# A change to a kernel

A Trainium2 kernel in raw Bass. Each change is traced through the code before it is run; then its result is given, and at the end why.

## The inputs

From the reference program:

~~~python
kernel_name = 'mk_cond_seq_d1_seqx_r2_4bd396'
~~~

The reference program's inputs, by name, type and shape:

~~~text
x: float32 [8, 1024, 512]
cond_1024: float32 [8, 512]
L0_cond_Wqkv: float32 [512, 1536]
L0_cond_Wproj: float32 [512, 512]
L0_cond_bproj: float32 [512]
L0_cond_W1: float32 [512, 2048]
L0_cond_b1: float32 [2048]
L0_cond_W2: float32 [2048, 512]
L0_cond_b2: float32 [512]
L0_cond_g1: float32 [512]
L0_cond_be1: float32 [512]
L0_cond_g2: float32 [512]
L0_cond_be2: float32 [512]
L0_cond_Wada: float32 [512, 3072]
L0_cond_bada: float32 [3072]
~~~

## The kernel

This version passes the check below. Parts that the changes do not touch are left out, as marked.

~~~python
from contextlib import ExitStack
import concourse.bass as bass
from concourse import mybir
ALU = mybir.AluOpType
ACT = mybir.ActivationFunctionType
AX_X = mybir.AxisListType.X
F32 = mybir.dt.float32
F32R = mybir.dt.float32r
P = 128
EPS = 1e-5
MASKED = -1e30
LOWEST = -3e38
GH = 4
HALF = 512
QUART = 256
# ... lines 16 to 19 left out
ERING = 8
SRING = 2
XB = 512
# ... lines 23 to 30 stand in the diff
Q, K = 0, 1
HIGH = (1, 0)
LOW = (0, 1)
QK_RING = 4
V_RING = 4
TURN_AT, TURN_AFTER = (23, 29, 33, 35), (7, 9, 10, 11)
TURN_AFTER_ALONE = (7, 8, 9, 10)
SPLIT_AT, SPLIT_LAST_AT = {37: 0, 38: 1, 39: 2}, 0
# ... lines 39 to 45 stand in the diff
O_COPY_AT = {10: (0, 0), 16: (0, 1), 0: (1, 2), 2: (1, 3)}
# ... lines 47 to 49 left out
RA = 256
# ... lines 51 to 60 left out
W2_SHIFT, W2_EARLY, W2_EARLY_AT = 4, 2, 36
PIECE_BODY = 13
# ... lines 63 to 72 left out
MAXES = (
# ... lines 74 to 83 left out
NMX = len(MAXES)
# ... lines 85 to 93 left out
assert sorted((qt, part) for chunks, _ in MAXES for qt, part, _, _ in chunks) == \
# ... lines 95 to 100 left out
    return None
# ... lines 102 to 111 stand in the diff
    eng.wait_ge(sem, value)
def build(nc, x, cond, Wqkv, Wproj, bproj, W1, b1, W2, b2, g1, be1, g2, be2, Wada, bada, out):
    B, T, D = x.shape
    H, HD = 16, 32
    F = W1.shape[1]
    KT = D // P
    FT = F // P
    ROWS = B * T
    QK3 = 3 * D
    SCALE = float(HD) ** -0.5
    IPB = H // GH
# ... lines 123 to 131 left out
    qk_dram = nc.dram_tensor("qk_split", (2, IPB, P, 2, ROWS), F32, kind="Internal").ap()
    v_dram = nc.dram_tensor("values", (ROWS, D), F32, kind="Internal").ap()
    o_dram = nc.dram_tensor("attended", (D, ROWS), F32, kind="Internal").ap()
    s_dram = nc.dram_tensor("sums", (H, ROWS), F32, kind="Internal").ap()
    mod_dram = nc.dram_tensor("modulation", (6, B, D), F32, kind="Internal").ap()
    with ExitStack() as keep:
        sems = {}
        def sem(name):
            if name not in sems:
                sems[name] = keep.enter_context(nc.semaphore(name))
            return sems[name]
        def sb(stack, name, shape, dt=F32):
            return stack.enter_context(nc.sbuf_tensor(name, shape, dt))
        def sb_full_low(stack, name, shape):
            with nc.sbuf_tensor(name + "_full", shape, F32) as full:
# ... lines 147 to 150 left out
        ident = sb(keep, "ident", [P, P])
        coef = sb(keep, "coef", [P, 4, B, KT])
        b1c = sb(keep, "b1c", [P, FT])
        gb = sb(keep, "gb", [P, 4, KT])
        power = sb(keep, "power", [P, NXR])
        att = ExitStack()
        wqkv_h = sb(att, "wqkv_h", [P, KT, QK3], F32R)
        wqkv, wqkv_l = sb_full_low(att, "wqkv", [P, KT, QK3])
        xin = sb(att, "xin", [P, NXR, D])
        xm_h = sb(att, "xm_h", [P, KT, XB], F32R)
        xm_l = sb(att, "xm_l", [P, KT, XB], F32R)
        qk_hl = sb(att, "qk_hl", [P, QK_RING, 2, XB])
        vout = sb(att, "vout", [P, V_RING, D])
        with nc.sbuf_tensor("wada", [P, 6, KT, D], F32) as wada:
            pass
        e = sb(att, "e", [P, ERING, GH, QUART])
        qst = sb(att, "qst", [P, 2, GH, HALF], F32R)
# ... lines 168 to 176 stand in the diff
        kst = sb(att, "kst", [P, GH, T + QUART], F32R)
        o_sb = sb(att, "o_sb", [P, 2, HALF])
        mask_q = sb(att, "mask_q", [P, 1, 1, P])
        sT = sb(att, "sT", [P, KT, B])
# ... lines 181 to 188 left out
        psS = psum(att, "psS", [P, GH, HALF])
        psT = psum(att, "psT", [P, 2, HALF])
        psA = psum(att, "psA", [P, 2, HALF])
# ... lines 192 to 234 left out
        qk_stored = [sem(f"qk_stored{s}") for s in range(QK_RING)]
        v_stored = [sem(f"v_stored{s}") for s in range(V_RING)]
        o_stored = [sem(f"o_stored{s}") for s in range(2)]
        A_NLO = A_NQK
# ... lines 239 to 241 left out
        wq_v = Wqkv.rearrange("(k p) n -> p k n", p=P)
        wa_v = Wada.rearrange("(k p) n -> p k n", p=P)
        W2_PIECES = FT // 2
        def w2_at(m):
            return (m + W2_SHIFT) % FT
        def w2_piece(t, n):
            return t[:, w2_at(2 * n):w2_at(2 * n) + 2, :]
        def past(eng, name):
            eng.sem_inc(sem(f"past_{name}"), 1)
        def group(u, ahead):
            i = u * 2 + ahead
            return i // IPB, i % IPB
        def score_bank(s, hp, with_a):
# ... lines 255 to 260 left out
        def ended(u, s, with_a, after_a):
            if s >= 0:
                return (u + AHEAD, item_ended(s)) if with_a and item_ended(s) is not None else None
            return (u - 1 + AHEAD, item_ended(s + BODY_STEPS)) if after_a and item_ended(s + BODY_STEPS) is not None \
                else None
        def item_bank(n, alone):
            return n % 2 if alone and n <= TURN_AFTER_ALONE[0] else 1
        def turn_bank(ia, k, alone):
            return 1 if not alone else 0 if ia > 0 else k % 2
        def key_cols(kt, par):
            c = P * kt + (T if kt < 2 and par else 0)
            return slice(c, c + P)
# ... lines 273 to 284 stand in the diff
                        wait(sp, sem("xn_ready"), ia)
                    else:
                        sp.wait_ge(sem("xm_lo"), ia * KT)
                    past(sp, "sp")
# ... lines 289 to 310 stand in the diff
                sp.wait_ge(sem("o_copied"), i * 4 + n + 1)
                past(sp, "sp")
                cols = bass.ds(b * T + QUART * (3 - n), QUART)
                sp.dma_start(o_dram[bass.ds(hg * P, P), cols], o_sb[:, n % 2, 0:QUART]).then_inc(o_stored[n % 2], 16)
                sp.dma_start(s_dram[bass.ds(hg * GH, GH), cols], o_sb[0:P:HD, n % 2, QUART:2 * QUART])\
                  .then_inc(o_stored[n % 2], 16)
            def load_rows(u, ahead, p, kind, tile, cols, done):
                b, hg = group(u, ahead)
# ... lines 319 to 331 left out
            def load_q(u, ahead, p):
                wait(sp, sem("scores_ready"), u * (2 * BODY_STEPS) + (ahead - 1) * (2 * NCH) + 4 * (LAST_SLOT[p] + 1))
                past(sp, "sp")
                c = QUART * (p % 2)
# ... lines 336 to 343 stand in the diff
                for tile, kind in ((kmx, K), (qmx, Q)):
                    src = qk_dram[kind, hg, :, HIGH[kind]] if isinstance(u, int) else \
                        qk_dram[kind, bass.ds(hg, 1), :, HIGH[kind]].rearrange("a p r -> (a p) r")
                    sp.dma_start(tile[:, ahead % 2, :].bitcast(F32), src[:, bass.ds(b * T, T)])\
                      .then_inc(max_loaded[ahead % 2], 16)
            def load_v(u, ahead):
                b, hg = group(u, ahead)
                for s in range(V_RING):
                    sp.wait_ge(v_stored[s], (b + 1) * (2 * A_NV // V_RING * 16))
                    past(sp, "sp")
                wait(sp, sem("pv_done"), u * BODY_SLOTS + (ahead - 1) * SLOTS)
# ... lines 355 to 383 stand in the diff
                wait(sp, sem("att_ready"), u)
# ... lines 385 to 395 left out
            def load_x_gate(u):
                wait(sp, sem("x1_based"), u)
                load_gate(gate1[:], 2, u, sem("gate1_loaded"))
                for dst, src in ((bias1[:, 0], bproj), (bias2[:, 0], b2)):
                    sp.dma_start(dst, src.partition_broadcast(P)).then_inc(sem("gate1_loaded"), 16)
                wait(sp, sem("turned2"), 2 * u)
                sp.dma_start(xc[:], x_rows[bass.ds(u * RA, RA)].rearrange("(r p) d -> p r d", p=P))\
                  .then_inc(sem("xc_loaded"), 16)
# ... lines 404 to 427 left out
                sp.wait_ge(sem("mod_stored"), 32)
                load_x_gate(0)
                load_gate2(0, 0)
            def w2_load(n):
                sp.dma_start(w2_piece(w2_full, n), w2_v[:, 2 * n:2 * n + 2, :]).then_inc(sem(f"w2_loaded{n}"), 16)
# ... lines 433 to 442 left out
            def body(u, with_a, with_ln, after_a, pieces):
                last = isinstance(u, int) and u == NU - 1
                for s in range(BODY_STEPS):
# ... lines 446 to 460 left out
                    if r in O_STORE_AT:
                        back, n = O_STORE_AT[r]
# ... lines 463 to 469 stand in the diff
                    if s in (1, 2, 3, 4) and s - 1 < pieces:
# ... lines 471 to 484 left out
            body(NU - 2, False, False, False, 4)
# ... lines 486 to 497 stand in the diff
                for par in range(2):
# ... lines 499 to 503 left out
                sp.wait_ge(sem(f"out_stored{par}"), 16 * (NA // 2))
# ... lines 505 to 531 stand in the diff
                    pe.wait_ge(sem("xn_ready"), ia + 1)
                if not alone:
                    pe.wait_ge(sem("a_copied"), (ia - 1) * A_ITEMS + TURN_AFTER[k])
                elif ia > 0 and k == 0:
                    pe.wait_ge(sem("a_copied"), (ia - 1) * A_ITEMS + TURN_AFTER_ALONE[0])
# ... lines 537 to 543 left out
            def a_item(ia, n, first, end, alone, turns):
                bank = item_bank(n, alone)
                if first == 0:
# ... lines 547 to 551 left out
                        pe.wait_ge(sem("a_copied"), ia * A_ITEMS)
                    elif alone and n <= TURN_AFTER_ALONE[0]:
                        pe.wait_ge(sem("a_copied"), ia * A_ITEMS + n - 1)
                    elif turns and n in TURN_AFTER:
                        pe.wait_ge(sem("a_modulated"), (ia + 1) * A_TURNS + TURN_AFTER.index(n) + 1)
                    else:
                        pe.wait_ge(sem("a_copied"), ia * A_ITEMS + n)
                for q in range(first, end):
                    k = q // 3
# ... lines 561 to 573 stand in the diff
                    mm.then_inc(sem("a_formed"), 1)
            def max_item(u, ahead, n):
                i = u * 2 + ahead
                if n == 0:
                    pe.wait_ge(max_loaded[ahead % 2], (u + ahead // 2 + 1) * 32)
                    wait(pe, sem("m_turned"), i)
                wait(pe, sem("max_reduced"), i * NMX + n)
                for qt, part, k0, w, col in placed(MAXES[n][0]):
                    for h in range(GH):
                        rows = slice(HD * h, HD * (h + 1))
                        mm = pe.matmul(psS[:, h, col:col + w], qmx[rows, ahead % 2, qt * P:(qt + 1) * P],
                                       kmx[rows, ahead % 2, k0:k0 + w], start=True, stop=True,
                                       skip_group_check=True)
                mm.then_inc(sem("max_formed"), 1)
            def max_turn(u, ahead):
                pe.wait_ge(sem("max_joined"), u * 2 + ahead + 1)
                pe.transpose(psS[0:GH * KTN, 0, 0:P], mxc[:].rearrange("p s h t -> p (s h t)"), ident[:])\
                  .then_inc(sem("max_turned"), 1)
# ... lines 592 to 669 left out
            def body(u, with_a, with_ln):
                last = isinstance(u, int) and u == NU - 1
                for s in range(BODY_STEPS):
# ... lines 673 to 680 left out
                    at = item_at(s) if with_a else None
                    late = s % 2 == 1 and at is not None and at[1] == 0
                    if at and not late and not ahead:
# ... lines 684 to 691 stand in the diff
# ... lines 692 to 703 left out
# ... lines 704 to 724 stand in the diff
# ... lines 725 to 776 left out
            for m in range(FT - OUT_LAG, FT):
# ... lines 778 to 788 stand in the diff
                ca, cb = (coef[:, w, b, k:k + 1] if isinstance(ia, int) else
                          coef[:, w, bass.ds(b, 1), k] for w in (0, 1))
# ... lines 791 to 803 stand in the diff
                c = s % NCH
                w = CHUNKS[c][3]
                if s % 2 == 0:
                    wait(act, sem("pv_done"), u * BODY_SLOTS + s // 2 - 2)
# ... lines 808 to 811 left out
            def o_copy(u, it, n):
                i = u * 2 + it
                wait(act, o_stored[n % 2], i * 64 + n // 2 * 32)
                act.wait_ge(sem("pv_done"), i * SLOTS + LAST_SLOT[3 - n] + 1)
                act.activation(o_sb[:, n % 2, :], psO, ACT.Copy).then_inc(sem("o_copied"), 1)
            def piece_high(u, q):
                n = (u - PIECE_BODY) * 4 + q
                act.wait_ge(sem(f"w1p_loaded{q}"), (u - PIECE_BODY + 1) * 16)
# ... lines 820 to 828 stand in the diff
                act.wait_ge(sem("m_turned"), u * 2 + ahead + 1)
                past(act, "act")
                act.dma_start(qst[96:97, half].rearrange("a j q -> a (j q)").bitcast(F32),
                              m_row[16 * half:16 * half + 16, :].bitcast(F32)).then_inc(m_loaded[half], 16)
# ... lines 833 to 851 left out
            def body(u, with_a, with_ln, after_a, pieces):
                last = isinstance(u, int) and u == NU - 1
                for s in range(BODY_STEPS):
                    h, r = divmod(s, NCH)
                    exps(u, s, with_a)
                    if r in O_COPY_AT:
# ... lines 858 to 865 stand in the diff
                        a_copy(u + AHEAD, item_ended(s), False)
# ... lines 867 to 870 left out
# ... lines 871 to 890 stand in the diff
# ... lines 891 to 917 left out
# ... lines 918 to 942 stand in the diff
                        dve.tensor_scalar(coef[:, 2 * c + w, :, k], turned[:, scale, k, :], 1.0,
                                          gb[:, 2 * c + w, k:k + 1], ALU.add, ALU.mult).then_inc(sem("coef_step"), 1)
                dve.wait_ge(sem("coef_step"), 2 * KT * (c + 1))
                dve.tensor_tensor(coef[:, 2 * c + 1].rearrange("p b k -> p k b"),
                                  coef[:, 2 * c + 1].rearrange("p b k -> p k b"), turned[:, shift], ALU.add)\
                   .then_inc(sem("coef_ready"), 1)
            def ln_stats(ia, r):
                dve.wait_ge(sem(f"x_loaded{r}"), 16 * (ia + 1))
                dve.bn_stats(stats[:, r], xin[:, r]).then_inc(sem("ln_stats"), 1)
            def ln_aggregate(ia):
                for r in range(NXR):
                    dve.wait_ge(sem("ln_stats"), ia * NXR + r + 1)
                    past(dve, "dve")
                    dve.bn_aggr(aggr[:, r], stats[:, r]).then_inc(sem("ln_aggr"), 1)
                dve.wait_ge(sem("ln_aggr"), ia * NXR + NXR)
                dve.tensor_scalar_add(veps[:], aggr[:, :, 1], EPS).then_inc(sem("ln_veps"), 1)
# ... lines 959 to 966 left out
            def layer_norm(ia):
# ... lines 968 to 973 stand in the diff
                dve.wait_ge(sem("a_modulated"), ia * A_TURNS + k + 1)
                if not (isinstance(ia, int) and ia == 0):
# ... lines 976 to 978 left out
                    else:
                        dve.wait_ge(sem("a_formed"), ia * A_ITEMS)
                high, low = (t[:, k].rearrange("p (r c) -> p r c", c=P) for t in (xm_h, xm_l))
                dve.tensor_copy(high, modulated(ia, k)).then_inc(sem("xm_hi"), 1)
# ... lines 983 to 993 stand in the diff
                chunks, diag = MAXES[n]
                if n == 0:
                    wait(dve, sem("max_joined"), i)
                dve.wait_ge(sem("max_formed"), i * NMX + n + 1)
                if diag is not None:
                    at = psS[:].rearrange("p h (j c) -> p h j c", c=P)[:, :, diag]
                    dve.tensor_tensor(at, at, mask_q[:].to_broadcast([P, GH, len(chunks), P]), ALU.add)\
                       .then_inc(sem("max_masked"), 1)
                    dve.wait_ge(sem("max_masked"), i * len(MASKED_PIECES) + MASKED_PIECES.index(n) + 1)
                for qt, part, _, w, col in placed(chunks):
                    reduce = dve.tensor_reduce(mx[:, part, :, qt], psS[:, :, col:col + w], AX_X, ALU.max)
                reduce.then_inc(sem("max_reduced"), 1)
            def max_join(u, ahead):
                i = u * 2 + ahead
                dve.wait_ge(sem("max_reduced"), i * NMX + NMX)
                first, second = (mx[:, part].rearrange("p h (s t) -> p s h t", s=2) for part in range(2))
                dve.tensor_tensor(mxc[:], first, second, ALU.max).then_inc(sem("max_joined"), 1)
            def max_row(u, ahead):
                i = u * 2 + ahead
                for s in range(2):
                    wait(dve, m_loaded[s], i * 16)
                dve.wait_ge(sem("max_turned"), i + 1)
                dve.tensor_copy(m_row[:], psS[0:GH * KTN, 0, 0:P]).then_inc(sem("m_turned"), 1)
            def body(u, with_a, with_ln, after_a):
                last = isinstance(u, int) and u == NU - 1
                for s in range(BODY_STEPS):
# ... lines 1020 to 1022 left out
                    if r == MAX_TURN_AT and not (last and h == 1):
                        max_row(u, h + 1)
                    if with_a and s == SPLIT_LAST_AT and not (isinstance(u, int) and u == 0):
# ... lines 1026 to 1033 stand in the diff
                    if item:
                        a_high(*item)
                    if with_ln and s in LN_STATS_AT:
                        ln_stats(u + AHEAD + 1, LN_STATS_AT.index(s))
                    if with_ln and s == LN_AGGR_AT:
                        ln_aggregate(u + AHEAD + 1)
# ... lines 1040 to 1080 stand in the diff
            body(NU - AHEAD - 1, True, False, True)
# ... lines 1082 to 1204 left out
        def _(pool):
            pool.memset(ident[:], 0.0).then_inc(sem("pool_set"), 1)
# ... lines 1207 to 1209 left out
            pool.affine_select(out=ident[:], in_=ident[:], compare_op=ALU.not_equal, fill=1.0, base=0,
                               pattern=[[-1, P]], channel_multiplier=1).then_inc(sem("ident_ready"), 1)
# ... lines 1212 to 1228 stand in the diff
                    pool.wait_ge(sem("exp_done"), (u * BODY_STEPS + s) * 2 + 2)
                    past(pool, "pool")
                    at = e[:, s % ERING, :, 0:P]
                    pool.affine_select(out=at, in_=at, compare_op=ALU.is_ge, fill=0.0, base=0,
                                       pattern=[[0, GH], [1, P]], channel_multiplier=-1).then_inc(sem("masked"), 1)
            def add(u, t):
                h, i = divmod(t, SLOTS)
                first, second, to = e[:, 2 * t % ERING], e[:, (2 * t + 1) % ERING], es[:, i % SRING]
# ... lines 1237 to 1257 left out
            def body(u, with_a, with_ln, after_a, pieces):
                for s in range(BODY_STEPS):
# ... lines 1260 to 1269 left out
                    for part in range(2):
                        q = PIECE_AT.get(s - PIECE_LOW_LAG - 2 * part)
# ... lines 1272 to 1283 stand in the diff
            past(pool, "pool")
# ... lines 1285 to 1334 left out
~~~

## The check

Each version is built for the chip and then run in the instruction-level simulator with its race detector on. The run must end, and the outputs must be finite and agree with the reference within bounds. A version can fail by a data race, a semaphore race, a deadlock, NaN or inf, wrong values, a read of memory that it has not written, or a refusal by the build. The simulator fills memory that was never written with NaN and refuses most reads of bytes that still belong to an earlier tile.

## Change 1, to the kernel above

~~~diff
--- before.py
+++ after.py
@@ -23,8 +23,8 @@
 NXR = XB // P
 AHEAD = 3
 A_TURNS = 4
-A_NV, A_NQK = 4, 8
-A_ITEMS = A_NV + A_NQK
+A_NQK, A_NV = 8, 4
+A_ITEMS = A_NQK + A_NV
 A_MM = 12
 A_SHARES = ((6, 0, 6), (2, 8, 2), (6, 0, 6), (1, 5, 1, 5), (2, 8, 2), (5, 1, 5, 1)) * 2
 A_STORE_LAG = 2
@@ -39,7 +39,10 @@
 LOAD_X_AT = (2, 3, 4, 5)
 LN_STATS_AT, LN_AGGR_AT, LN_NORM_AT = (8, 10, 12, 14), 15, (17, 18, 20, 21)
 MAX_AT = {1: (1, 3), 3: (1, 4), 5: (1, 5), 7: (1, 6), 9: (1, 7), 11: (1, 8)} | {15: (2, 0), 17: (2, 1), 19: (2, 2)}
-MAX_FIRST_AT = dict(enumerate([(1, n) for n in range(6)])) | {7: (1, 6), 9: (1, 7), 11: (1, 8)}
+MAX_ALONE_AT = {(1, 5): (0, 0), (1, 6): (0, 1), (1, 7): (0, 2), (1, 8): (0, 3), (1, 9): (0, 4), (1, 10): (0, 5),
+                (2, 0): (0, 6), (2, 1): (0, 7), (2, 3): (0, 8), (2, 6): (1, 0), (2, 8): (1, 1), (2, 10): (1, 2)}
+TURN_ALONE_AT, PLACE_ALONE_AT = (2, 5), (2, 7)
+MOD_FORM_AT, MOD_TURN_AT = 7, 9
 JOIN_AT, MAX_TURN_AT = 12, 13
 PLACE_AT = {15: (1, 1), 1: (0, 0)}
 LOAD_MAX_AT, LOAD_V_AT = 9, 12
@@ -102,10 +105,8 @@
 def item_ended(s):
     at = item_at(s) if s >= 0 else None
     return at[0] if at and at[2] == A_MM and at[1] < A_MM else None
-def max_at(u, h):
-    if isinstance(u, int) and u == 0 and h == 0:
-        return MAX_FIRST_AT | {r: piece for r, piece in MAX_AT.items() if piece[0] == 2}
-    return MAX_AT
+def mod_place(n, half):
+    return (32 * (2 * n + half), 0, 0) if n < 2 else (32 * (n - 2), 1, 256 * half)
 def wait(eng, sem, value):
     if isinstance(value, int) and value <= 0:
         return
@@ -168,9 +169,10 @@
         es = sb(att, "es", [P, SRING, GH, QUART])
         xn_first = es[:].rearrange("p s h q -> p (s h q)").rearrange("p (r d) -> p r d", r=NXR)
         with ExitStack() as setup:
-            bada_sb = sb(setup, "bada_sb", [B, 6, D])
-            mod = sb(setup, "mod", [B, 6, D])
-            csb = sb(setup, "csb", [B, 4, D])
+            bada_sb = sb(setup, "bada_sb", [P, 2, D])
+            mod = sb(setup, "mod", [P, 2, D])
+            csb = sb(setup, "csb", [B, D])
+            silu = sb(setup, "silu", [P, 3, KT * B])
         vst = sb(att, "vst", [P, 2, KTN, GH * HD])
         qmx = sb(att, "qmx", [P, 2, T], F32R)
         kmx = sb(att, "kmx", [P, 2, T], F32R)
@@ -273,12 +275,9 @@
         block = keep.enter_context(nc.Block())
         @block.sync
         def _(sp):
-            sp.dma_start(csb[:, 0], cond).then_inc(sem("cond_loaded"), 16)
-            sp.dma_start(bada_sb[:], bada.rearrange("(n d) -> n d", n=6).partition_broadcast(B))\
-              .then_inc(sem("bada_loaded"), 16)
-            for n, v in enumerate((g1, be1, g2, be2)):
-                sp.dma_start(gb[:, n], v).then_inc(sem("small_loaded"), 16)
-            sp.dma_start(b1c[:], b1).then_inc(sem("small_loaded"), 16)
+            sp.dma_start(csb[:], cond).then_inc(sem("cond_loaded"), 16)
+            for n in range(2):
+                sp.dma_start(wada[:, n], wa_v[:, :, n * D:(n + 1) * D]).then_inc(sem(f"wada_loaded{n}"), 16)
             def load_x(ia, r):
                 if r == 0:
                     if isinstance(ia, int) and ia <= AHEAD + 1:
@@ -289,22 +288,24 @@
                 sp.dma_start(xin[:, r], x_rows[bass.ds(ia * XB + r * P, P)]).then_inc(sem(f"x_loaded{r}"), 16)
             for r in range(NXR):
                 load_x(0, r)
-            for n in range(6):
+            for c in range(3):
+                sp.dma_start(wqkv[:, :, c * D:(c + 1) * D], wq_v[:, :, c * D:(c + 1) * D])\
+                  .then_inc(sem(f"wqkv_loaded{c}"), 16)
+            for r in range(NXR):
+                load_x(1, r)
+            for n in range(2, 6):
                 sp.dma_start(wada[:, n], wa_v[:, :, n * D:(n + 1) * D]).then_inc(sem(f"wada_loaded{n}"), 16)
-                if n == 1:
-                    for k in range(KT):
-                        sp.dma_start(wqkv[:, k], wq_v[:, k]).then_inc(sem(f"wqkv_loaded{k}"), 16)
-            def store_modulation(first, end):
-                sp.wait_ge(sem("mod_ready"), end)
+            def store_gates():
+                for n in (2, 5):
+                    at, part, _ = mod_place(n, 0)
+                    sp.wait_ge(sem("mod_ready"), n + 3)
+                    past(sp, "sp")
+                    sp.dma_start(mod_dram[n], mod[at:at + B, part]).then_inc(sem("mod_stored"), 16)
+            def a_store(ia, n):
+                sp.wait_ge(sem("a_lo_done"), ia * A_NLO + n + 1)
                 past(sp, "sp")
-                sp.dma_start(mod_dram[first:end].rearrange("n b d -> b n d"), mod[:, first:end])\
-                  .then_inc(sem("mod_stored"), 16)
-            def a_store(ia, n):
-                m = n - A_NV
-                sp.wait_ge(sem("a_lo_done"), ia * A_NLO + m + 1)
-                past(sp, "sp")
-                sp.dma_start(qk_dram[m // IPB, m % IPB, :, :, bass.ds(ia * XB, XB)],
-                             qk_hl[:, m % QK_RING]).then_inc(qk_stored[m % QK_RING], 16)
+                sp.dma_start(qk_dram[n % 2, n // 2, :, :, bass.ds(ia * XB, XB)],
+                             qk_hl[:, n % QK_RING]).then_inc(qk_stored[n % QK_RING], 16)
             def o_store(u, it, n):
                 i = u * 2 + it
                 b, hg = i // IPB, i % IPB
@@ -336,8 +337,12 @@
                 load_rows(u, ahead, p, Q, qst[:, p // 2], slice(c, c + QUART), q_loaded)
             def load_max(u, ahead):
                 b, hg = group(u, ahead)
-                for s in (hg,) if isinstance(u, int) else range(QK_RING):
-                    sp.wait_ge(qk_stored[s], (b + 1) * (2 * A_NQK // QK_RING * 16))
+                if isinstance(u, int) and u == 0 and ahead < 2:
+                    own = {2 * hg + kind: 2 + 1 for kind in (Q, K)}
+                else:
+                    own = dict.fromkeys(range(QK_RING), (b + 1) * (2 * A_NQK // QK_RING))
+                for s, stores in own.items():
+                    sp.wait_ge(qk_stored[s], stores * 16)
                     past(sp, "sp")
                 wait(sp, sem("max_formed"), u * (2 * NMX) + (ahead - 1) * NMX)
                 past(sp, "sp")
@@ -355,29 +360,32 @@
                 past(sp, "sp")
                 src = v_dram[bass.ds(b * T, T)].rearrange("(k p) c -> p k c", p=P)
                 sp.dma_start(vst[:, ahead % 2], src[:, :, bass.ds(hg * P, P)]).then_inc(v_loaded[ahead % 2], 16)
-            store_modulation(0, 2)
-            for r in range(NXR):
-                load_x(1, r)
-            for ia in range(2):
-                for n in range(A_NV, A_ITEMS):
-                    if n == A_NV + 3:
-                        for r in range(NXR):
-                            load_x(ia + 2, r)
-                    a_store(ia, n)
-                    if ia == 1 and n == A_NV + IPB:
-                        store_modulation(2, 6)
-                        sp.wait_ge(sem("mod_stored"), 32)
-                        sp.wait_ge(sem("mod_turned"), 6)
-                        load_max(0, 0)
+            for n in range(A_NQK):
+                a_store(0, n)
+                if n == 5:
+                    for r in range(NXR):
+                        load_x(2, r)
+            store_gates()
+            sp.wait_ge(sem("cond_turned"), 1)
+            for n in range(A_NQK):
+                a_store(1, n)
+                if n in (1, 3):
+                    load_max(0, n // 2)
+                if n == 5:
+                    for r in range(NXR):
+                        load_x(3, r)
             load_k(0, 0, 0)
             load_q(0, 0, 3)
             for p in (1, 2, 3):
                 load_k(0, 0, p)
             for p in (2, 1):
                 load_q(0, 0, p)
-            load_max(0, 1)
+            for n in range(2):
+                a_store(AHEAD - 1, n)
+            sp.wait_ge(sem("mod_stored"), 32)
+            sp.wait_ge(sem("mod_turned"), 2)
             load_v(0, 0)
-            for n in range(A_NV, A_ITEMS):
+            for n in range(2, A_NQK):
                 a_store(AHEAD - 1, n)
             def load_attended(u):
                 rows = bass.ds(u * RA, RA)
@@ -463,7 +471,7 @@
                         if not (isinstance(u, int) and u == 0 and h < back):
                             o_store(u, h - back, n)
                     item = ended(u, s - A_STORE_LAG, with_a, after_a)
-                    if item and item[1] >= A_NV:
+                    if item and item[1] < A_NQK:
                         a_store(*item)
                     if with_ln and s in LOAD_X_AT:
                         load_x(u + AHEAD + 1, LOAD_X_AT.index(s))
@@ -486,12 +494,14 @@
             body(NU - 1, False, False, False, 2)
             o_store(NU - 1, 1, 2)
             sp.wait_ge(sem("pv_done"), NIT * SLOTS)
-            for n in range(W2_EARLY, W2_PIECES):
+            for n in range(W2_EARLY, W2_PIECES // 2):
+                w2_load(n)
+            load_x_gate(1)
+            for n in range(W2_PIECES // 2, W2_PIECES):
                 w2_load(n)
             o_store(NU - 1, 1, 3)
             for n in range(2):
                 sp.wait_ge(o_stored[n], 64 * NIT)
-            load_x_gate(1)
             during(0, 0, False, True)
             during(1, 1, True, True)
             with sp.Fori(1, NA // 2 - 1) as uu:
@@ -505,27 +515,36 @@
         @block.tensor
         def _(pe):
             pe.wait_ge(sem("ident_ready"), 1)
+            pe.wait_ge(sem("cond_loaded"), 16)
+            for k in range(KT):
+                mm = pe.transpose(psA[:, 0, k * B:(k + 1) * B], csb[:, k * P:(k + 1) * P], ident[0:B, 0:B])
+            mm.then_inc(sem("cond_turned"), 1)
             pe.wait_ge(sem("silu_ready"), 1)
-            for k in range(KT):
-                mm = pe.transpose(psA[:, 0, k * B:(k + 1) * B], csb[:, 3, k * P:(k + 1) * P], ident[0:B, 0:B])
-            mm.then_inc(sem("cond_turned"), 1)
-            pe.wait_ge(sem("cond_copied"), 1)
             def modulation(first, end):
-                for n in range(first, end + 1):
-                    if n < end:
-                        pe.wait_ge(sem(f"wada_loaded{n}"), 16)
-                        wait(pe, sem("mod_ready"), n - 1)
-                        for k in range(KT):
-                            mm = pe.matmul(psT[0:B, n % 2, :], sT[:, k, :], wada[:, n, k, :],
-                                           start=(k == 0), stop=(k == KT - 1))
-                        mm.then_inc(sem("mod_formed"), 1)
-                    if n > first:
-                        pe.wait_ge(sem("mod_ready"), n)
-                        for k in range(KT):
-                            c = ((n - 1) * KT + k) * B
-                            mm = pe.transpose(psS[:, int(n > 2), c:c + B], mod[:, n - 1, k * P:(k + 1) * P], ident[0:B, 0:B])
-                        mm.then_inc(sem("mod_turned"), 1)
+                for n in range(first, end):
+                    pe.wait_ge(sem(f"wada_loaded{n}"), 16)
+                jobs = [(n, half) for n in range(first, end) for half in range(2)] if first == 0 else \
+                    [(n, None) for n in range(first, end)]
+                for k in range(KT):
+                    for n, half in jobs:
+                        at, part, c = mod_place(n, half or 0)
+                        cols = slice(0, D) if half is None else slice(256 * half, 256 * (half + 1))
+                        w = cols.stop - cols.start
+                        mm = pe.matmul(psT[at:at + B, part, c:c + w], sT[:, k, :], wada[:, n, k, cols],
+                                       start=(k == 0), stop=(k == KT - 1), skip_group_check=True)
+                mm.then_inc(sem("mod_formed"), 1)
+            def mod_turn(c, shift, scale, ready):
+                pe.wait_ge(sem("mod_ready"), ready)
+                for n in (shift, scale):
+                    for k in range(KT):
+                        at, part, first = mod_place(n, k // 2)
+                        col = (n * KT + k) * B
+                        mm = pe.transpose(psS[:, c, col:col + B],
+                                          mod[at:at + B, part, first + k % 2 * P:first + (k % 2 + 1) * P],
+                                          ident[at:at + B, at:at + B])
+                mm.then_inc(sem("mod_turned"), 1)
             modulation(0, 2)
+            mod_turn(0, 0, 1, 4)
             def a_turn(ia, k, alone):
                 bank = turn_bank(ia, k, alone)
                 if k == 0:
@@ -561,13 +580,14 @@
                     if n == 0 and q % 3 == 0:
                         pe.wait_ge(sem("xm_lo"), ia * KT + k + 1)
                     ends = dict(start=(q == 0), stop=(q == A_MM - 1), skip_group_check=True)
-                    if n < A_NV:
-                        a, w = ((xm_h, wqkv_h), (xm_h, wqkv_l), (xm_l, wqkv_h))[q % 3]
-                        mm = pe.matmul(psA[:, bank, :], a[:, k, n * P:(n + 1) * P], w[:, k, 2 * D:3 * D], **ends)
-                    else:
-                        m = n - A_NV
+                    if n < A_NQK:
+                        m = n % 2 * IPB + n // 2
                         a, w = ((xm_h, wqkv_h), (xm_l, wqkv_h), (xm_h, wqkv_l))[q % 3]
                         mm = pe.matmul(psA[:, bank, :], w[:, k, m * P:(m + 1) * P], a[:, k, :], **ends)
+                    else:
+                        m = n - A_NQK
+                        a, w = ((xm_h, wqkv_h), (xm_h, wqkv_l), (xm_l, wqkv_h))[q % 3]
+                        mm = pe.matmul(psA[:, bank, :], a[:, k, m * P:(m + 1) * P], w[:, k, 2 * D:3 * D], **ends)
                     if n == A_ITEMS - 1 and q % 3 == 2 and k < KT - 1:
                         mm.then_inc(sem("xm_freed"), 1)
                 if end == A_MM and first < A_MM:
@@ -684,8 +704,8 @@
                         a_item(u + AHEAD, *at, False, with_ln)
                     if r == MAX_TURN_AT and not (last and h == 1):
                         max_turn(u, h + 1)
-                    if r in max_at(u, h):
-                        d, n = max_at(u, h)[r]
+                    if r in MAX_AT:
+                        d, n = MAX_AT[r]
                         if not (last and h + d >= 2):
                             max_item(u, h + d, n)
                     if s % 2 == 1 and not (isinstance(u, int) and u == 0 and s == 1):
@@ -704,21 +724,25 @@
             for k in range(A_TURNS):
                 a_turn(0, k, True)
             for ia in range(AHEAD):
-                if ia == 0:
-                    pe.wait_ge(sem("wqkv_lo"), KT // 2)
-                    pe.wait_ge(sem("wqkv_lo_pool"), KT // 2)
-                if ia == 1:
-                    modulation(2, 6)
                 for n in range(A_ITEMS):
+                    if ia == 0 and n < 2:
+                        pe.wait_ge(sem("wqkv_lo"), n + 1)
+                    if ia == 0 and n == A_NQK:
+                        pe.wait_ge(sem("wqkv_lo_pool"), KT)
                     a_item(ia, n, 0, A_MM, True, False)
-                    if ia == AHEAD - 1:
-                        if n == 0:
+                    if (ia, n) == (0, MOD_FORM_AT):
+                        modulation(2, 6)
+                    if (ia, n) == (0, MOD_TURN_AT):
+                        mod_turn(1, 3, 4, 8)
+                    if (ia, n) in MAX_ALONE_AT:
+                        ahead, piece = MAX_ALONE_AT[ia, n]
+                        if (ahead, piece) == (0, 0):
                             pe.wait_ge(sem("coef_ready"), 2)
-                        if 0 < n <= NMX:
-                            max_item(0, 0, n - 1)
+                        max_item(0, ahead, piece)
+                    if (ia, n) == TURN_ALONE_AT:
+                        max_turn(0, 0)
                     if n in TURN_AFTER_ALONE:
                         a_turn(ia + 1, TURN_AFTER_ALONE.index(n), True)
-            max_turn(0, 0)
             pe.wait_ge(sem("kst_set"), 1)
             pe.wait_ge(sem("ones_set"), 1)
             body(0, True, True)
@@ -778,11 +802,21 @@
                 mlp_out(NA - 1, m)
         @block.scalar
         def _(act):
-            act.wait_ge(sem("cond_loaded"), 16)
-            act.activation(csb[:, 1], csb[:, 0], ACT.Exp, scale=-1.0).then_inc(sem("cond_exp"), 1)
+            def load_bada(n, half):
+                at, part, c = mod_place(n, half or 0)
+                cols = slice(n * D, (n + 1) * D) if half is None else slice(n * D + 256 * half, n * D + 256 * (half + 1))
+                act.dma_start(bada_sb[at:at + B, part, c:c + cols.stop - cols.start], bada[cols].partition_broadcast(B))\
+                   .then_inc(sem(f"bada_loaded{part}"), 16)
+            for n in range(2):
+                for half in range(2):
+                    load_bada(n, half)
+            for n, v in enumerate((g1, be1, g2, be2)):
+                act.dma_start(gb[:, n], v).then_inc(sem("small_loaded"), 16)
             act.wait_ge(sem("cond_turned"), 1)
-            act.activation(sT[:].rearrange("p k b -> p (k b)"), psA[:, 0, 0:KT * B], ACT.Copy)\
-               .then_inc(sem("cond_copied"), 1)
+            act.activation(silu[:, 0], psA[:, 0, 0:KT * B], ACT.Exp, scale=-1.0).then_inc(sem("cond_exp"), 1)
+            act.dma_start(b1c[:], b1).then_inc(sem("small_loaded"), 16)
+            for n in range(2, 6):
+                load_bada(n, None)
             def a_modulate(ia, k, alone):
                 b = ia // 2
                 act.wait_ge(sem("a_turned"), ia * A_TURNS + k + 1)
@@ -791,13 +825,13 @@
                 act.activation(modulated(ia, k), psA[:, turn_bank(ia, k, alone), :].rearrange("p (r c) -> p r c", c=P),
                                ACT.Identity, scale=ca, bias=cb).then_inc(sem("a_modulated"), 1)
             def a_copy(ia, n, alone):
-                if n < A_NV:
-                    wait(act, v_stored[n % V_RING], (ia * (A_NV // V_RING) + n // V_RING) * 16)
-                    dst, src = vout[:, n % V_RING], psA[:, item_bank(n, alone), :]
+                if n < A_NQK:
+                    wait(act, qk_stored[n % QK_RING], (ia * (A_NQK // QK_RING) + n // QK_RING) * 16)
+                    dst, src = qk_hl[:, n % QK_RING, LOW[n % 2]], psA[:, item_bank(n, alone), :]
                 else:
-                    m = n - A_NV
-                    wait(act, qk_stored[m % QK_RING], (ia * (A_NQK // QK_RING) + m // QK_RING) * 16)
-                    dst, src = qk_hl[:, m % QK_RING, LOW[m // IPB]], psA[:, item_bank(n, alone), :]
+                    m = n - A_NQK
+                    wait(act, v_stored[m % V_RING], (ia * (A_NV // V_RING) + m // V_RING) * 16)
+                    dst, src = vout[:, m % V_RING], psA[:, item_bank(n, alone), :]
                 act.wait_ge(sem("a_formed"), ia * A_ITEMS + n + 1)
                 act.activation(dst, src, ACT.Copy).then_inc(sem("a_copied"), 1)
             def exps(u, s, with_a):
@@ -820,9 +854,10 @@
                 act.activation(wa_h[:, bass.ds(n, 1)], wa[:, bass.ds(n, 1)], ACT.Copy)\
                    .then_inc(sem("w1p_hi"), 1)
             def v_store(ia, n):
+                m = n - A_NQK
                 act.wait_ge(sem("a_copied"), ia * A_ITEMS + n + 1)
                 past(act, "act")
-                act.dma_start(v_dram[bass.ds(ia * XB + n * P, P)], vout[:, n]).then_inc(v_stored[n], 16)
+                act.dma_start(v_dram[bass.ds(ia * XB + m * P, P)], vout[:, m]).then_inc(v_stored[m], 16)
             def place_max(u, ahead, half):
                 wait(act, sem("scores_ready"),
                      u * (2 * BODY_STEPS) + (ahead - 1) * (2 * NCH) + 4 * (LAST_SLOT[2 * half] + 1))
@@ -858,8 +893,9 @@
                         back, n = O_COPY_AT[r]
                         if not (isinstance(u, int) and u == 0 and h < back):
                             o_copy(u, h - back, n)
-                    if with_a and item_ended(s - 1) is not None and item_ended(s - 1) < A_NV:
-                        v_store(u + AHEAD, item_ended(s - 1))
+                    item = ended(u, s - 1, with_a, after_a)
+                    if item and item[1] >= A_NQK:
+                        v_store(*item)
                     if r in PLACE_AT and not (last and h + PLACE_AT[r][0] == 2):
                         place_max(u, h + PLACE_AT[r][0], PLACE_AT[r][1])
                     if with_a and item_ended(s) is not None:
@@ -871,20 +907,32 @@
                     if last and s == FIRST_MODULATE_AT:
                         act.wait_ge(sem("small_loaded"), 5 * 16)
                         modulate2(0, 0)
-            for k in range(KT):
-                act.wait_ge(sem(f"wqkv_loaded{k}"), 16)
-                act.activation(wqkv_h[:, k, :], wqkv[:, k, :], ACT.Copy).then_inc(sem("wqkv_hi"), 1)
+            def wqkv_high(c):
+                act.wait_ge(sem(f"wqkv_loaded{c}"), 16)
+                cols = slice(c * D, (c + 1) * D)
+                act.activation(wqkv_h[:, :, cols], wqkv[:, :, cols], ACT.Copy).then_inc(sem("wqkv_hi"), 1)
+            def a_high_alone(ia, n):
+                act.wait_ge(sem("a_copied"), ia * A_ITEMS + n + 1)
+                act.activation(qk_hl[:, n % QK_RING, HIGH[n % 2]].bitcast(F32R), qk_hl[:, n % QK_RING, LOW[n % 2]],
+                               ACT.Copy).then_inc(sem("qk_hi"), 1)
+            wqkv_high(0)
             act.wait_ge(sem("coef_ready"), 1)
             for k in range(A_TURNS):
                 a_modulate(0, k, True)
+            for c in (1, 2):
+                wqkv_high(c)
             for ia in range(AHEAD):
                 for n in range(A_ITEMS):
                     a_copy(ia, n, True)
-                    if 0 < n <= A_NV:
+                    if n < A_NQK:
+                        a_high_alone(ia, n)
+                    if n > A_NQK:
                         v_store(ia, n - 1)
                     if n in TURN_AFTER_ALONE:
                         a_modulate(ia + 1, TURN_AFTER_ALONE.index(n), True)
-            place_max(0, 0, 1)
+                    if (ia, n) == PLACE_ALONE_AT:
+                        place_max(0, 0, 1)
+                v_store(ia, A_ITEMS - 1)
             body(0, True, True, False, 0)
             with act.Fori(1, NU - AHEAD - 1) as u:
                 body(u, True, True, True, 0)
@@ -918,25 +966,26 @@
         @block.vector
         def _(dve):
             dve.memset(mx[:], LOWEST).then_inc(sem("mx_set"), 1)
-            dve.memset(kst[96:97].bitcast(F32), -1.0).then_inc(sem("kst_set"), 1)
             dve.wait_ge(sem("cond_exp"), 1)
-            dve.tensor_scalar_add(csb[:, 1], csb[:, 1], 1.0).then_inc(sem("silu_step"), 1)
+            dve.tensor_scalar_add(silu[:, 0], silu[:, 0], 1.0).then_inc(sem("silu_step"), 1)
             dve.wait_ge(sem("silu_step"), 1)
-            dve.reciprocal(csb[:, 2], csb[:, 1]).then_inc(sem("silu_step"), 1)
+            dve.reciprocal(silu[:, 1], silu[:, 0]).then_inc(sem("silu_step"), 1)
             dve.wait_ge(sem("silu_step"), 2)
-            dve.tensor_tensor(csb[:, 3], csb[:, 0], csb[:, 2], ALU.mult).then_inc(sem("silu_ready"), 1)
-            def wqkv_low(k):
-                dve.wait_ge(sem("wqkv_hi"), k + 1)
-                dve.tensor_tensor(wqkv_l[:, k, :], wqkv[:, k, :], wqkv_h[:, k, :].bitcast(F32),
+            dve.tensor_tensor(sT[:].rearrange("p k b -> p (k b)"), psA[:, 0, 0:KT * B], silu[:, 1], ALU.mult)\
+               .then_inc(sem("silu_ready"), 1)
+            def wqkv_low(c):
+                dve.wait_ge(sem("wqkv_hi"), c + 1)
+                cols = slice(c * D, (c + 1) * D)
+                dve.tensor_tensor(wqkv_l[:, :, cols], wqkv[:, :, cols], wqkv_h[:, :, cols].bitcast(F32),
                                   ALU.subtract).then_inc(sem("wqkv_lo"), 1)
-            dve.wait_ge(sem("bada_loaded"), 16)
-            def modulation(first, end):
-                for n in range(first, end):
-                    dve.wait_ge(sem("mod_formed"), n + 1)
-                    dve.tensor_tensor(mod[:, n], psT[0:B, n % 2, :], bada_sb[:, n], ALU.add)\
-                       .then_inc(sem("mod_ready"), 1)
+            def modulation(part, w):
+                dve.wait_ge(sem(f"bada_loaded{part}"), 4 * 16)
+                dve.wait_ge(sem("mod_formed"), part + 1)
+                for at in range(0, P, 32):
+                    dve.tensor_tensor(mod[at:at + B, part, 0:w], psT[at:at + B, part, 0:w], bada_sb[at:at + B, part, 0:w],
+                                      ALU.add).then_inc(sem("mod_ready"), 1)
             def coefficients(c, shift, scale):
-                dve.wait_ge(sem("mod_turned"), 2 + 4 * c)
+                dve.wait_ge(sem("mod_turned"), c + 1)
                 turned = psS[:, c, 0:6 * KT * B].rearrange("p (n k b) -> p n k b", n=6, k=KT)
                 for k in range(KT):
                     for w in range(2):
@@ -968,6 +1017,8 @@
                 for r in range(NXR):
                     ln_stats(ia, r)
                 ln_aggregate(ia)
+                if ia == 0:
+                    modulation(0, 256)
                 for r in range(NXR):
                     normalise(ia, r)
             def a_split(ia, k):
@@ -983,11 +1034,9 @@
                 dve.wait_ge(sem("xm_hi"), ia * KT + k + 1)
                 dve.tensor_tensor(low, modulated(ia, k), high.bitcast(F32), ALU.subtract).then_inc(sem("xm_lo"), 1)
             def a_high(ia, n):
-                if n >= A_NV:
-                    m = n - A_NV
+                if n < A_NQK:
                     dve.wait_ge(sem("a_copied"), ia * A_ITEMS + n + 1)
-                    dve.tensor_copy(qk_hl[:, m % QK_RING, HIGH[m // IPB]].bitcast(F32R),
-                                    qk_hl[:, m % QK_RING, LOW[m // IPB]])\
+                    dve.tensor_copy(qk_hl[:, n % QK_RING, HIGH[n % 2]].bitcast(F32R), qk_hl[:, n % QK_RING, LOW[n % 2]])\
                        .then_inc(sem("qk_hi"), 1)
             def max_item(u, ahead, n):
                 i = u * 2 + ahead
@@ -1026,8 +1075,8 @@
                         a_split(u + AHEAD, KT - 1)
                     if with_ln and s in SPLIT_AT:
                         a_split(u + AHEAD + 1, SPLIT_AT[s])
-                    if r in max_at(u, h):
-                        d, n = max_at(u, h)[r]
+                    if r in MAX_AT:
+                        d, n = MAX_AT[r]
                         if not (last and h + d >= 2):
                             max_item(u, h + d, n)
                     item = ended(u, s - 1, with_a, after_a)
@@ -1040,41 +1089,38 @@
                     if with_ln and s in LN_NORM_AT:
                         normalise(u + AHEAD + 1, LN_NORM_AT.index(s))
             layer_norm(0)
-            modulation(0, 1)
-            wqkv_low(0)
-            modulation(1, 2)
             dve.wait_ge(sem("small_loaded"), 5 * 16)
             coefficients(0, 0, 1)
-            wqkv_low(2)
+            wqkv_low(0)
             for k in range(KT):
                 a_split(0, k)
+            wqkv_low(1)
+            dve.wait_ge(sem("mx_set"), 1)
+            dve.wait_ge(sem("masks_ready"), 1)
             for ia in range(AHEAD):
-                if ia == 1:
-                    modulation(2, 6)
-                    coefficients(1, 3, 4)
                 for n in range(A_ITEMS):
+                    if (ia, n) in MAX_ALONE_AT:
+                        max_item(0, *MAX_ALONE_AT[ia, n])
+                    if (ia, n) == TURN_ALONE_AT:
+                        max_join(0, 0)
+                        max_row(0, 0)
                     if n == 3 and ia < AHEAD - 1:
                         layer_norm(ia + 1)
-                    if n == 0 and ia == AHEAD - 1:
+                    if (ia, n) == (0, MOD_FORM_AT + 1):
+                        modulation(1, D)
+                    if (ia, n) == (1, 0):
+                        coefficients(1, 3, 4)
+                    if (ia, n) == (AHEAD - 1, 2):
+                        for r in range(NXR):
+                            ln_stats(AHEAD, r)
+                        ln_aggregate(AHEAD)
+                    if (ia, n) == (AHEAD - 1, 4):
                         for r in range(NXR):
                             normalise(AHEAD, r)
                     if n == A_ITEMS - 1:
                         for k in range(KT - 1):
                             a_split(ia + 1, k)
-                    a_high(ia, n)
-                    if ia == AHEAD - 1:
-                        if n == 0:
-                            dve.wait_ge(sem("mx_set"), 1)
-                            dve.wait_ge(sem("masks_ready"), 1)
-                        if 0 < n <= NMX:
-                            max_item(0, 0, n - 1)
                 a_split(ia + 1, KT - 1)
-                if ia == AHEAD - 2:
-                    for r in range(NXR):
-                        ln_stats(AHEAD, r)
-                    ln_aggregate(AHEAD)
-            max_join(0, 0)
-            max_row(0, 0)
             body(0, True, True, False)
             with dve.Fori(1, NU - AHEAD - 1) as u:
                 body(u, True, True, True)
@@ -1212,17 +1258,20 @@
             pool.memset(ones[:], 1.0).then_inc(sem("ones_set"), 1)
             pool.affine_select(out=mask_q[:, 0, 0], in_=mask_q[:, 0, 0], compare_op=ALU.is_ge, fill=MASKED, base=0,
                                pattern=[[-1, P]], channel_multiplier=1).then_inc(sem("masks_ready"), 1)
+            pool.wait_ge(sem("ones_set"), 1)
+            pool.wait_ge(sem("masks_ready"), 1)
+            pool.memset(kst[96:97].bitcast(F32), -1.0).then_inc(sem("kst_set"), 1)
+            pool.wait_ge(sem("kst_set"), 1)
             def low(dst, full, high):
                 return pool.tensor_tensor(dst, full, high.bitcast(F32), ALU.subtract)
             def a_rstd(ia):
                 pool.wait_ge(sem("ln_veps"), ia + 1)
                 pool.tensor_tensor(rstd[:], veps[:], power[:], ALU.pow).then_inc(sem("ln_rstd"), 1)
             def a_low(ia, n):
-                if n >= A_NV:
-                    m = n - A_NV
-                    pool.wait_ge(sem("qk_hi"), ia * A_NQK + m + 1)
-                    at = qk_hl[:, m % QK_RING, LOW[m // IPB]]
-                    pool.tensor_tensor(at.bitcast(F32R), at, qk_hl[:, m % QK_RING, HIGH[m // IPB]],
+                if n < A_NQK:
+                    pool.wait_ge(sem("qk_hi"), ia * A_NQK + n + 1)
+                    at = qk_hl[:, n % QK_RING, LOW[n % 2]]
+                    pool.tensor_tensor(at.bitcast(F32R), at, qk_hl[:, n % QK_RING, HIGH[n % 2]],
                                        ALU.subtract).then_inc(sem("a_lo_done"), 1)
             def mask(u, s):
                 if s % NCH in DIAG:
@@ -1272,12 +1321,13 @@
                         if q is not None and q < pieces:
                             piece_low(u, q, part)
             a_rstd(0)
-            for k in (1, 3):
-                pool.wait_ge(sem("wqkv_hi"), k + 1)
-                low(wqkv_l[:, k, :], wqkv[:, k, :], wqkv_h[:, k, :]).then_inc(sem("wqkv_lo_pool"), 1)
+            pool.wait_ge(sem("wqkv_hi"), 3)
+            for k in range(KT):
+                low(wqkv_l[:, k, 2 * D:3 * D], wqkv[:, k, 2 * D:3 * D], wqkv_h[:, k, 2 * D:3 * D])\
+                    .then_inc(sem("wqkv_lo_pool"), 1)
             for ia in range(AHEAD):
                 for n in range(A_ITEMS):
-                    if n == (3 if ia < AHEAD - 1 else 0):
+                    if n == 3:
                         a_rstd(ia + 1)
                     a_low(ia, n)
             pool.wait_ge(sem("xm_lo"), (AHEAD + 1) * KT)
~~~

### Trace

1. The hunks in order.
- Items: Q/K are now n=0..7, V n=8..11. `MAX_ALONE_AT`, `TURN_ALONE_AT`, `PLACE_ALONE_AT`, `MOD_*_AT` are new; `mod_place` replaces `max_at`.
- `bada_sb` and `mod` become [P,2,D], `csb` [B,D]; `silu` is new.
- SP: loads reordered, `wqkv` loaded by column third, `store_gates`, `qk_dram[n%2, n//2]`, new `load_max` waits, new waits before `load_v(0,0)`, `load_x_gate(1)` earlier.
- PE: raw cond transposed, modulation packed in four quadrants of `psT`, `mod_turn`, max items inside the prologue.
- ACT: `bada`, `gb` and `b1c` loads, Exp from `psA`, `wqkv_high`, `a_high_alone`, `v_store` through `ended`.
- DVE: silu into `sT`, `modulation(part, w)`, prologue reordered, `a_high` removed from it.
- Pool: `kst` memset, V third of `wqkv_l`, `a_rstd` at n==3.

2. Sizes. `vout[P,V_RING,D]` takes `psA[:, bank, :]`, so D=512, KT=4, IPB=4, T=2·XB=1024. `mod_place` needs B≤32. `mod_place`: n=0→0,32; n=1→64,96 (part 0); n=2..5→0,32,64,96 (part 1).

3. Silu. PE writes `psA` bank 0 and raises `cond_turned`. ACT reads it and raises `cond_exp`. DVE reads it after `cond_exp`, so the two reads do not overlap. PE waits for `silu_ready` before any later `psA` write. The final `tensor_tensor` has one PSUM input, which is legal.

4. Modulation matmuls. Four groups share one `psT` bank, each with `start=(k==0)`. The Trainium skill (PSUM — Partial Sum Buffer) states that a first matmul clears bits only on the quadrants it writes, and that groups in different quadrants are independent. B≤32 at 0/32/64/96 meets this. DVE reads only `[at:at+B, part, 0:w]`. For part 0, PE and `load_bada` wrote columns 0:256 (c=0); for part 1 they wrote 0:512. `bada_loaded0` and `bada_loaded1` each receive four DMAs, and each wait is the full 64.

5. `mod_ready`. Part 0 gives 1..4, part 1 gives 5..8 in order at=0,32,64,96. `mod_turn(0,..,4)` and `mod_turn(1,..,8)` wait for full sets. `store_gates` waits 5 for n=2 (at 0) and 8 for n=5 (at 96), both correct. `mod_turn` for n=0, k=2 reads partition 32, column 0, which is half 1; for n=3, k=2 it reads partition 32, column 256. Both are right.

6. Do the `mod_turn` transposes collide across row tiles? Operands start at partitions 0, 32, 64, 96 while all write bank c of `psS`, with no wait between them. The same PSUM page states that different row tiles may not reach one bank at once and that software must separate them. Whether a transpose of B rows at partition 32 is issued as a separate row tile is decided by the builder; the printed lines do not show it. This stays a possible conflict or refusal.

7. Weights. `wqkv_hi` counts 1 (Q), 2 (K), 3 (V). PE waits `wqkv_lo` 1 before n=0 (m=0, Q columns), 2 before n=1 (m=4, columns 512.., K), and `wqkv_lo_pool` 4 before n=8. ACT issues `wqkv_high(1)` after `a_modulate(0,·)` and before `a_copy(0,0)`. DVE's `wqkv_low(1)` therefore completes without needing item 1. There is no cycle.

8. Q/K ring. Slot n%4 always has kind n%2, two stores per ia. `a_copy` waits (2ia+n//4)·16. `load_max(0,0)` follows `a_store(1,1)` and waits slots 0,1 at 48: stores (0,0),(0,4),(1,0). Could store (1,4) fill the count early? It is issued later on SP, after the wait. `load_max(0,1)` is the same with slots 2,3. For the loop, (b+1)·64: store 4(b+1)+1 of a slot could be in flight, but `a_copy` of the next use waits for the previous store of that slot, so at most one is in flight per slot.

9. `qk_hi` order. ACT gives 24 in the prologue, DVE gives 25 onward. DVE's first `a_high(3,0)` waits `a_copied`≥37, which ACT raises after `a_high_alone(2,7)` in queue order. ACT's queue is strict FIFO. Also, `a_copy(2,11)` and the `v_store` waits lie between them. A detector that does not chain completion on one engine could still object; the printed lines do not settle this.

10. Setup memory reused by `vst` and `qmx`. Setup bytes per partition: `bada_sb` 0–4096, `mod` 4096–8192, `csb` 8192–10240, `silu` 48·B from 10240. `vst` is 2·KTN·512; `kmx` slices and 8 query tiles give KTN=8, so 8192 bytes. `qmx` is at 8192–16384, over `csb` and `silu`. Before `load_max(0,0)`, SP has waited `cond_turned` (last `csb` read) and `mod_ready` 8, a DVE increment later than the last `silu` read. `vst` covers `bada_sb` and `mod`. `load_v(0,0)` waits `mod_stored` 32 and `mod_turned` 2, and `mod_ready` 8 covers `bada_sb`. `kst` starts at 24576, clear of setup, so Pool's early memset is safe.

11. `wada` aliases `e`, `qst` onward (48 KiB; `e` 32 KiB, `qst` 16 KiB). PE's last `wada` read is at (0,7). `load_q` and `place_max` follow waits derived from later PE work (`mod_ready` 8, `m_turned`). That closes it.

12. Max items against `psS` banks 0,1. PE waits `coef_ready` 2 before max (0,0). DVE reaches `coefficients(1)` at (1,0), needing `mod_turned` 2 from PE (0,9). PE (0,9) needs `mod_ready` 8 from DVE (0,8), which needs `mod_formed` 2 from PE (0,7). The chain is forward. `max_item(0,1,0)` waits `m_turned` 1, given by DVE at (2,5).

13. Deadlock in ia=1, 2. DVE (1,3) `layer_norm(2)` needs `load_x(2)`, issued after `a_store(0,5)`. Its Pool `a_rstd(2)` precedes `a_low(1,3)`, which gates `a_store(1,3)`; DVE depends on neither. PE's max (1,5) needs `load_max(0,0)`, issued earlier. DVE `a_split` at (1,11) follows max (1,10), while PE's turns 0..3 need only ACT and `a_copied`. PE's `a_turn(3,0)` at (2,7) needs `normalise(3)` at DVE (2,4), which needs `a_rstd(3)` after `a_low(2,2)`. That needs `a_copy(2,2)` waiting `qk_stored[2]`≥64, from stores of ia≤1. `a_copy(2,4)` needs `a_store(2,0)`, which follows `load_k`/`load_q`; their middle lines are left out. `a_copy(2,6)` needs `a_store(2,2)` after `load_v(0,0)`, which waits `v_stored`≥32 from ia=0,1, already issued. ACT's `place_max(0,0,1)` at (2,7) needs `m_turned` 1 from (2,5). No cycle appears.

14. V stores in the loop. Item 11 ends at the end of a body and is stored through `ended(..., after_a)`, the same path as the former Q/K tail. `load_v` waits (b+1)·32. Batch 1 needs ia=3, finished at the start of u=1, while group i=4 is loaded about then or later, depending on omitted lines. `load_x_gate(1)` waits `x1_based` 1 and `turned2` 2 before `o_store(NU-1,1,3)`. Whether these depend on that store or the later W2 pieces is in omitted lines; `modulate2(0,0)` runs inside the last body, which suggests block 0 is handled there.

15. Weighing. No certain fault follows from the printed lines. The possible ones, in order met: the `mod_turn` transposes from four start partitions into one bank, the mixed incrementers of `qk_hi`, the earlier `load_x_gate(1)`. The riskiest traced access is `load_v(0,0)` over `mod`, closed by `sp.wait_ge(sem("mod_stored"), 32)` and `sp.wait_ge(sem("mod_turned"), 2)`. A pass is forecast, with real doubt.

Verdict before the run: it passes the check (chance of passing: 52 in 100).

### Result

The version failed with a data race.

~~~text
PsumBankConflict: PSUM bank conflict (core 0): PE WRITE(psS) and the earlier PE WRITE(psS) both use PSUM bank 0, partitions 0-31, and nothing orders them: the earlier instruction is PE instruction #22 and engine PE is only synchronized with PE instructions through #20. PSUM collision: two Tensor Engine matmuls from different row tiles (stationary operands at SBUF partitions 0 and 32, tiling mode 32x128) write the same PSUM bank quadrant (partitions 0-127 and 0-127) without ordering. The PE array runs different row tiles of one tiling mode concurrently; on trn2 this is NRT error 1004 (PSUM_COLLISION) at 4 or more fp32 columns per matmul and silently wrong sums at 1-2 columns.
Prior Instruction I-1799 :  PE Matmult out=[dt.float32@psS_set+8:[[2048, 128], [1, 8]]] in=[dt.float32@ident_set:[[128, 8], [1, 8]], dt.float32@mod_set+128:[[1024, 8], [1, 128]]] start_tensor_calc=True stop_tensor_calc=True is_transpose=True tile_size=(32, 128) tile_position=(0, 0) 
Current Instruction I-1800 :  PE Matmult out=[dt.float32@psS_set+16:[[2048, 128], [1, 8]]] in=[dt.float32@ident_set+4128:[[128, 8], [1, 8]], dt.float32@mod_set+32768:[[1024, 8], [1, 128]]] start_tensor_calc=True stop_tensor_calc=True is_transpose=True tile_size=(32, 128) tile_position=(32, 0) 
~~~

## Trying a fix

Step 6 found this. I-1799 is the `mod_turn` transpose for n=0, k=1, at partition 0; I-1800 is k=2, at partition 32, both into `psS` bank 0. Each later change of row tile, in either call, needs a completion wait between its transposes.

~~~diff
--- before.py
+++ after.py
@@ -539,4 +539,8 @@
                     for k in range(KT):
                         at, part, first = mod_place(n, k // 2)
+                        step = (KT // 2 if n == scale else 0) + k // 2
+                        if k % 2 == 0 and step > 0:
+                            mm.then_inc(sem("mod_turn_step"), 1)
+                            pe.wait_ge(sem("mod_turn_step"), c * (KT - 1) + step)
                         col = (n * KT + k) * B
                         mm = pe.transpose(psS[:, c, col:col + B],
~~~

PE now waits for each pair of transposes before the next pair starts, so no two row tiles write bank c together. The waits count 1 to 3 in the first call and 4 to 6 in the second, matching three increments each. The last transpose still raises only `mod_turned`, so its waiters keep their counts. One more semaphore is used. The remaining doubt is a later fault, in the regrouped prologue or the earlier `load_x_gate(1)`, that this one hid. Chance of passing: 62 in 100.

The patched version passed the check.

The run confirms that ordering the transposes inside `mod_turn` cures the fault; the patched version was not run on a chip. Of its six waits, four separate different row tiles. In `mod_turn(1, 3, 4, 8)` all transposes of n=3 start at partition 32 and those of n=4 at 64, so the waits for 4 and 6 add order that is not needed. The doubt about a hidden second fault did not come true in the check.

## Why change 1 failed

The Trainium skill (PSUM — Partial Sum Buffer) states that different row tiles must not write one bank at once and that software must separate them. The original kernel packed its transposes into banks too, but read `mod[:, n - 1, ...]` and `ident[0:B, 0:B]` from partition 0, a single row tile. A chip would likely be harmed too: that page reports error 1004 from 4 fp32 columns per matmul, and these write B=8.

The trace in hindsight. Step 6 found the place and the rule, then left it open: "Whether a transpose of B rows at partition 32 is issued as a separate row tile is decided by the builder; the printed lines do not show it." That could have been settled. The Trainium skill (TensorE: Matmul & The Clock Gate) states that a transpose is a matmul and that the row tile position must match the operands' start partition, which `mod[at:at + B, ...]` and `ident[at:at + B, at:at + B]` print. Step 15 listed this first, in the order met, but called `load_v(0,0)` over `mod` the riskiest traced access and forecast a pass.

One correction to step 6: four start partitions occur only for c=0; c=1 has 32 and 64. Step 13 is also wrong that the turns at (1,7) to (1,10) need only ACT and `a_copied`: `pe.wait_ge(sem("xn_ready"), ia + 1)` also makes PE wait for the normalised rows of `layer_norm(2)`. DVE issues that at (1,3), so this adds no cycle.

The trace's other two suspicions, the mixed incrementers of `qk_hi` and the earlier `load_x_gate(1)`, stand unchanged in the patched version. The simulator accepted them, which settles nothing about the chip.

To carry over. When a change moves the SBUF operands of small PE matmuls or transposes to start partitions 32, 64 or 96, list the start partition and output bank of each consecutive instruction. Two different start partitions of one tiling mode writing the same bank and quadrant need separate banks, or a semaphore wait or an explicit drain between them.
